# A change to a kernel

A Trainium2 kernel in Tile for eight cores. Each change is traced through the code before it is run; then its result is given, and at the end why.

## The inputs

From the reference program:

~~~python
kernel_name = 'mk_hybrid_d1_jaxref_r4_d764dd'
~~~

The reference program's inputs, by name, type and shape, before any split over the cores:

~~~text
L0_attn_a_x: bfloat16 [2, 2048, 256]
L0_attn_a_W_qkv: bfloat16 [256, 768]
L0_attn_a_b_qkv: bfloat16 [768]
L0_attn_a_ln_w: bfloat16 [256]
L0_attn_a_ln_b: bfloat16 [256]
L0_attn_b_W_q: bfloat16 [256, 256]
L0_attn_b_b_q: bfloat16 [256]
L0_attn_b_W_k: bfloat16 [256, 256]
L0_attn_b_b_k: bfloat16 [256]
L0_attn_b_W_v: bfloat16 [256, 256]
L0_attn_b_b_v: bfloat16 [256]
L0_attn_b_W_o: bfloat16 [256, 256]
L0_attn_b_b_o: bfloat16 [256]
L0_ffn_Wg: bfloat16 [256, 8]
L0_ffn_bg: bfloat16 [8]
L0_ffn_W1: bfloat16 [8, 256, 512]
L0_ffn_b1: bfloat16 [8, 512]
L0_ffn_W2: bfloat16 [8, 512, 256]
L0_ffn_b2: bfloat16 [8, 256]
~~~

## The kernel

This version passes the check below.

~~~python
import ml_dtypes
import numpy as np
import concourse.bass as bass
import concourse.tile as tile
from concourse import mybir
BF = mybir.dt.bfloat16
F32 = mybir.dt.float32
U32 = mybir.dt.uint32
ALU = mybir.AluOpType
ACTF = mybir.ActivationFunctionType
AX = mybir.AxisListType
T = 2048
D = 256
C = 256
E = 8
H = 512
def input_shard_spec():
    return {}
def _tables():
    a = np.arange(128)[:, None]
    b = np.arange(128)[None, :]
    band = ((b >= a - 64) & (b <= a - 1)).astype(np.float32) / 128.0
    tri = np.zeros((128, 128), np.float32)
    tri[:64, :64] = (b >= a)[:64, :64] / 128.0
    ident = np.eye(128, dtype=np.float32)
    blk = (a // 16 == b // 16).astype(np.float32)
    blk17 = np.repeat((a // 16 == np.arange(8)[None, :]).astype(np.float32), 17, axis=1)
    shared = np.concatenate([ident, band, tri, blk, blk17], axis=1).astype(ml_dtypes.bfloat16)
    first = band.copy()
    first[:64] = 0.0
    mask0 = np.stack([first] + [band] * 7)
    n = np.arange(8)[:, None] * C + np.arange(C)[None, :]
    dec = np.exp(-n.astype(np.float64) / T)
    decp = np.ascontiguousarray(dec.reshape(8, 2, 128).transpose(0, 2, 1)).astype(np.float32)
    decp = np.concatenate([decp, (1e-6 / decp.astype(np.float64)).astype(np.float32)], axis=2)
    iota = np.tile(np.arange(8, dtype=np.float32)[None, None, :], (8, 128, 1))
    mine = np.concatenate([decp, iota, mask0.astype(np.float32)], axis=2)
    return shared, np.ascontiguousarray(mine)
def kernel(tc, ins, outs):
    nc = tc.nc
    x = ins["L0_attn_a_x"]
    out = outs[0]
    shared_np, mine_np = _tables()
    shared_d = nc.inline_tensor(shared_np, name="c_shared")
    mine_d = nc.inline_tensor(mine_np, name="c_mine")
    from contextlib import ExitStack
    with ExitStack() as st:
        cp = st.enter_context(tc.sbuf_pool(name="const", bufs=1))
        wp = st.enter_context(tc.sbuf_pool(name="work", bufs=2))
        hp = st.enter_context(tc.sbuf_pool(name="hid", bufs=9))
        ps_h = st.enter_context(tc.psum_pool(name="psh", bufs=2))
        ps_o = st.enter_context(tc.psum_pool(name="pso", bufs=2))
        ps_m = st.enter_context(tc.psum_pool(name="psm", bufs=4))
        nc.scalar.preload_act_table_set("gelu_and_others")
        pid = nc.sync.partition_id()
        row0 = pid * C
        haloff = ((pid + 7) % 8) * C + 192
        xs = [cp.tile([128, 2, D], BF, name=f"xs{b}") for b in range(2)]
        halo = cp.tile([128, D], BF, name="halo")
        wqkv = cp.tile([128, 2, 768], BF, name="wqkv")
        shared = cp.tile([128, 648], BF, name="shared")
        mine = cp.tile([128, 140], F32, name="mine")
        dec, iota, mask0 = mine[:, 0:4], mine[:, 4:12], mine[:, 12:140]
        browa = cp.tile([6, 128], BF, name="browa")
        brow = cp.tile([34, 128], BF, name="brow")
        wg = cp.tile([128, 2, E], BF, name="wg")
        w1 = cp.tile([128, E, 2, H], BF, name="w1")
        w2 = cp.tile([128, E, 4, D], BF, name="w2")
        b2 = cp.tile([128, D], BF, name="b2")
        wraw = cp.tile([128, 4, 2, D], BF, name="wraw")
        bkr = cp.tile([128, D], BF, name="bkr")
        lnw = cp.tile([128, D], BF, name="lnw")
        lnb = cp.tile([128, D], BF, name="lnb")
        bva = cp.tile([128, D], BF, name="bva")
        bvb = cp.tile([128, D], BF, name="bvb")
        bob = cp.tile([128, D], BF, name="bob")
        bgb = cp.tile([128, E], BF, name="bgb")
        warm = cp.tile([128, 256], BF, name="warm")
        nc.vector.memset(warm[:], 0.0)
        nc.vector.memset(bva[:], 0.0)
        nc.vector.memset(bkr[:], 0.0)
        nc.vector.memset(b2[:], 0.0)
        def bcast(name, n, lo=0):
            return ins[name][:].unsqueeze(0)[:, lo : lo + n].broadcast_to([128, n])
        nc.scalar.dma_start(out=shared[:], in_=shared_d[:, :])
        nc.scalar.dma_start(out=browa[0:6, :], in_=ins["L0_attn_a_b_qkv"].rearrange("(j p) -> j p", p=128))
        nc.gpsimd.dma_start(out=bva[0:1, :], in_=ins["L0_attn_a_b_qkv"][512:768].unsqueeze(0))
        nc.gpsimd.dma_start(out=lnb[:], in_=bcast("L0_attn_a_ln_b", D))
        nc.gpsimd.dma_start(out=lnw[:], in_=bcast("L0_attn_a_ln_w", D))
        nc.sync.dma_start(out=xs[0][:], in_=x[0, bass.ds(row0, C), :].rearrange("(n p) d -> p n d", p=128))
        for b in range(2):
            nc.sync.dma_start(out=halo[64 * b : 64 * b + 64, :], in_=x[b, bass.ds(haloff, 64), :])
        nc.sync.dma_start(out=wqkv[:], in_=ins["L0_attn_a_W_qkv"].rearrange("(k p) n -> p k n", p=128))
        nc.sync.dma_start(out=xs[1][:], in_=x[1, bass.ds(row0, C), :].rearrange("(n p) d -> p n d", p=128))
        nc.sync.dma_start(out=mine[:], in_=mine_d[bass.ds(pid, 1), :, :].rearrange("o p f -> p (o f)"))
        nc.sync.dma_start(out=brow[0:32, :], in_=ins["L0_ffn_b1"].rearrange("e (j p) -> (e j) p", p=128))
        nc.sync.dma_start(out=brow[32:34, :], in_=ins["L0_attn_b_b_q"].rearrange("(j p) -> j p", p=128))
        nc.sync.dma_start(out=wg[:], in_=ins["L0_ffn_Wg"].rearrange("(k p) e -> p k e", p=128))
        nc.sync.dma_start(out=bgb[:], in_=bcast("L0_ffn_bg", E))
        for i, nm in enumerate("qkvo"):
            nc.sync.dma_start(out=wraw[:, i], in_=ins["L0_attn_b_W_" + nm].rearrange("(o p) c -> p o c", p=128))
        for e in range(0, E, 2):
            nc.sync.dma_start(
                out=w1[:, e : e + 2], in_=ins["L0_ffn_W1"][e : e + 2].rearrange("e (k p) h -> p e k h", p=128)
            )
            if e == 0:
                nc.sync.dma_start(out=b2[0:8, :], in_=ins["L0_ffn_b2"][:, :])
            nc.sync.dma_start(
                out=w2[:, e : e + 2], in_=ins["L0_ffn_W2"][e : e + 2].rearrange("e (k p) d -> p e k d", p=128)
            )
        nc.sync.dma_start(out=bvb[:], in_=bcast("L0_attn_b_b_v", D))
        nc.sync.dma_start(out=bob[:], in_=bcast("L0_attn_b_b_o", D))
        nc.sync.dma_start(out=bkr[0:1, :], in_=ins["L0_attn_b_b_k"][:].unsqueeze(0))
        ident = shared[:, 0:128]
        band = shared[:, 128:256]
        tri = shared[0:64, 256:320]
        blk = shared[:, 384:512]
        blk17 = shared[:, 512:648]
        row0_ones = cp.tile([128, 128], BF, name="row0_ones")
        nc.vector.memset(row0_ones[:], 0.0)
        nc.vector.memset(row0_ones[0:1, :], 1.0)
        vs = [cp.tile([128, 3, D], BF, name=f"v{i}") for i in range(2)]
        sBs = [cp.tile([128, 128], BF, name=f"sB{i}") for i in range(2)]
        for sb in sBs:
            nc.vector.memset(sb[:], 0.0)
        mhalf = cp.tile([128, 2], F32, name="mhalf")
        nc.vector.memset(mhalf[:], -0.5)
        bvd = cp.tile([128, 2, D], F32, name="bvd")
        def warm_up(n):
            pw = ps_o.tile([128, 256], F32, name="pwarm", tag="o")
            for i in range(n):
                nc.tensor.matmul(pw[:], warm[:, 0:128], warm[:], start=True, stop=True)
        bqk = cp.tile([128, 6], F32, name="bqk")
        bcol = cp.tile([128, 34], F32, name="bcol")
        def bias_cols(dst, src, n):
            pt = ps_h.tile([128, n], BF, name="pt_b", tag="ph")
            nc.tensor.transpose(pt[:], src[:], ident[0:n, 0:n])
            nc.scalar.copy(dst[:], pt[:])
        wT = cp.tile([128, 4, 2, D], BF, name="wT")
        def weight_T():
            def turn(i, pool, tag):
                pt = pool.tile([128, 2, D], BF, name="pt_w", tag=tag)
                for k in range(2):
                    for o in range(2):
                        nc.tensor.transpose(
                            pt[:, k, 128 * o : 128 * o + 128], wraw[:, i, o, 128 * k : 128 * k + 128], ident
                        )
                return pt
            pts = [turn(i, ps_o, "o") for i in range(2)]
            yield
            for i in range(2):
                evac("dve", wT[:, i], pts[i][:])
                yield
            for i in (2, 3):
                evac(("act", "dve")[i - 2], wT[:, i], turn(i, ps_m, "m")[:])
                yield
        def evac(eng, dst, src):
            if eng == "act":
                nc.scalar.copy(dst, src)
            else:
                nc.vector.tensor_copy(dst, src)
        def ln_stats(srcs, tag, fine=False):
            n = len(srcs)
            bs = wp.tile([128, n, 6], F32, name="bs", tag="bs" + tag)
            for i, s in enumerate(srcs):
                nc.vector.bn_stats(bs[:, i], s)
            return ln_close(bs, n, tag, fine)
        def ln_close(bs, n, tag, fine=False):
            mv = wp.tile([128, n, 2], F32, name="mv", tag="mv" + tag)
            rs = wp.tile([128, n], F32, name="rs", tag="rs" + tag)
            for i in range(n):
                nc.vector.bn_aggr(mv[:, i], bs[:, i])
            if fine:
                for i in range(n):
                    nc.vector.tensor_scalar_add(rs[:, i : i + 1], mv[:, i, 1:2], 1e-5)
                for i in range(n):
                    nc.gpsimd.tensor_tensor(rs[:, i : i + 1], rs[:, i : i + 1], mhalf[:, 0:1], ALU.pow)
                return mv, rs
            nc.vector.tensor_scalar_add(rs[:], mv[:, :, 1], 1e-5)
            nc.gpsimd.tensor_tensor(rs[:], rs[:], mhalf[:, 0:n], ALU.pow)
            return mv, rs
        def normalize(dst, src, mv, rs, i):
            nc.vector.tensor_scalar(dst, src, mv[:, i, 0:1], rs[:, i : i + 1], ALU.subtract, ALU.mult)
        xnT = cp.tile([128, 2, 2, 384], BF, name="xnT")
        kTs = [cp.tile([128, 2, 384], BF, name=f"kT{i}") for i in range(2)]
        nc.vector.memset(xnT[:, :, :, 320:384], 0.0)
        for kt in kTs:
            nc.vector.memset(kt[:, :, 320:384], 0.0)
        def halo_ln():
            mv, rs = ln_stats([halo[:]], "h")
            yield
            hn = wp.tile([128, D], BF, name="hn")
            normalize(hn[:], halo[:], mv, rs, 0)
            yield
            pt = ps_m.tile([128, 2, 128], BF, name="pt_h", tag="m")
            for k in range(2):
                nc.tensor.transpose(pt[:, k], hn[:, 128 * k : 128 * k + 128], ident)
            nc.vector.tensor_copy(xnT[:, :, :, 0:64], pt[:].rearrange("p k (b t) -> p k b t", b=2))
            yield
        def transpose2(tile, dst, eng):
            if eng in ("both", "acts"):
                for n in range(2):
                    pt = ps_m.tile([128, 2, 128], BF, name="pt_x", tag="m")
                    for k in range(2):
                        nc.tensor.transpose(pt[:, k], tile(n, k), ident)
                    evac("act" if eng == "acts" or (eng, n) == ("both", 0) else "dve", dst[:, :, 128 * n : 128 * n + 128], pt[:])
            else:
                pt = ps_m.tile([128, 2, 2, 128], BF, name="pt_x", tag="m")
                for n in range(2):
                    for k in range(2):
                        nc.tensor.transpose(pt[:, k, n], tile(n, k), ident)
                evac(eng, dst, pt[:].rearrange("p k n t -> p k (n t)"))
        def ln_T(srcs, dst, tag, eng, split=False, fine=False, on_act=False):
            bs = wp.tile([128, 2, 6], F32, name="bs", tag="bs" + tag)
            nc.vector.bn_stats(bs[:, 0], srcs[0])
            if split:
                yield
            nc.vector.bn_stats(bs[:, 1], srcs[1])
            mv, rs = ln_close(bs, 2, tag, fine)
            if on_act:
                nb = wp.tile([128, 2], F32, name="nb", tag="nb" + tag)
                nc.gpsimd.tensor_scalar(nb[:], mv[:, :, 0], -1.0, None, ALU.mult)
                nc.gpsimd.tensor_tensor(nb[:], nb[:], rs[:], ALU.mult)
            yield
            xns = []
            for n in range(2):
                xn = wp.tile([128, D], BF, name="xn", tag=f"xn{n}{tag}")
                if on_act:
                    nc.scalar.activation(
                        xn[:], srcs[n], ACTF.Identity, bias=nb[:, n : n + 1], scale=rs[:, n : n + 1]
                    )
                else:
                    normalize(xn[:], srcs[n], mv, rs, n)
                xns.append(xn)
            yield
            transpose2(lambda n, k: xns[n][:, 128 * k : 128 * k + 128], dst, eng)
            yield
        x1 = [cp.tile([128, 2, D], F32, name=f"x1_{b}") for b in range(2)]
        sums = cp.tile([128, 2], F32, name="sums")
        def attn_a(b):
            yield from ln_T(
                [xs[b][:, n] for n in range(2)], xnT[:, :, b, 64:320], "a", "acts" if b == 0 else "act",
                split=b == 1, fine=b == 0, on_act=b == 1,
            )
            xlb = wp.tile([128, 2, D], F32, name="xlb")
            def add_lnb():
                for n in range(2):
                    nc.gpsimd.tensor_tensor(xlb[:, n], xs[b][:, n], lnb[:], ALU.add)
            if b == 0:
                add_lnb()
            qT = wp.tile([128, 2, C], BF, name="qT")
            kT = kTs[b]
            def query(j):
                pq = ps_m.tile([128, C], F32, name="pq", tag="m")
                for k in range(2):
                    nc.tensor.matmul(
                        pq[:], wqkv[:, k, 128 * j : 128 * j + 128], xnT[:, k, b, 64:320],
                        start=(k == 0), stop=(k == 1),
                    )
                nc.scalar.activation(qT[:, j], pq[:], ACTF.Identity, bias=bqk[:, j : j + 1])
            def key(j, eng):
                pk = ps_m.tile([128, 320], F32, name="pk", tag="m")
                for k in range(2):
                    nc.tensor.matmul(
                        pk[:], wqkv[:, k, 256 + 128 * j : 384 + 128 * j], xnT[:, k, b, 0:320],
                        start=(k == 0), stop=(k == 1),
                    )
                if eng == "act":
                    nc.scalar.activation(kT[:, j, 0:320], pk[:], ACTF.Identity, bias=bqk[:, 2 + j : 3 + j])
                else:
                    nc.vector.tensor_scalar_add(kT[:, j, 0:320], pk[:], bqk[:, 2 + j : 3 + j])
            if b == 0:
                query(0)
                query(1)
                key(0, "dve")
                key(1, "act")
            else:
                query(0)
                key(0, "act")
                yield
                query(1)
                key(1, "act")
            yield
            v = vs[b]
            def value(n):
                if b == 1 and n < 2:
                    pv = ps_o.tile([128, D], F32, name="pv", tag="o")
                else:
                    pv = ps_m.tile([128, D], F32, name="pv", tag="m")
                for k in range(2):
                    nc.tensor.matmul(
                        pv[:], xnT[:, k, b, 128 * n : 128 * n + 128], wqkv[:, k, 512:768],
                        start=(k == 0), stop=False,
                    )
                nc.tensor.matmul(pv[:], row0_ones[:], bva[:], start=False, stop=True)
                nc.scalar.copy(v[:, n], pv[:])
            value(0)
            if b == 1:
                yield
            value(1)
            yield
            if b == 1:
                add_lnb()
            sAs = []
            for n in range(2):
                sc = ps_m.tile([128, 192], F32, name="sc", tag="m")
                for k in range(2):
                    nc.tensor.matmul(
                        sc[:, 0:128], kT[:, k, 128 * n : 128 * n + 128], qT[:, k, 128 * n : 128 * n + 128],
                        start=(k == 0), stop=(k == 1),
                    )
                for k in range(2):
                    nc.tensor.matmul(
                        sc[:, 128:192], kT[:, k, 128 * n + 128 : 128 * n + 256],
                        qT[:, k, 128 * n + 64 : 128 * n + 128], start=(k == 0), stop=(k == 1),
                    )
                sA = wp.tile([128, 128], BF, name="sA", tag=f"sA{n}")
                sAs.append(sA)
                nc.vector.tensor_tensor(sA[:], sc[:, 0:128], mask0 if n == 0 else band, ALU.mult)
                nc.vector.tensor_tensor(sBs[n][0:64, 64:128], sc[0:64, 128:192], tri, ALU.mult)
            value(2)
            yield
            pos = []
            for n in range(2):
                po = ps_m.tile([128, D], F32, name="po", tag="m")
                nc.tensor.matmul(po[:], sAs[n][:], v[:, n], start=True, stop=False)
                nc.tensor.matmul(po[:], sBs[n][:], v[:, n + 1], start=False, stop=True)
                pos.append(po)
            yield
            mv, rs = ln_stats([po[:] for po in pos], "o", fine=b == 0)
            ts = []
            for n in range(2):
                t = wp.tile([128, D], F32, name="t_o", tag=f"t_o{n}")
                nc.vector.scalar_tensor_tensor(t[:], pos[n][:], mv[:, n, 0:1], lnw[:], ALU.subtract, ALU.mult)
                ts.append(t)
            yield
            for n in range(2):
                nc.vector.scalar_tensor_tensor(
                    x1[b][:, n], ts[n][:], rs[:, n : n + 1], xlb[:, n], ALU.mult, ALU.add,
                    **({"accum_out": sums[:, n : n + 1]} if b == 0 else {}),
                )
            yield
        Gbs = [cp.tile([128, 2, 128], BF, name=f"Gb{i}") for i in range(2)]
        for gb in Gbs:
            nc.vector.memset(gb[:], 0.0)
        class Ffn:
            def __init__(self, i, src, dst):
                self.i = i
                self.src, self.dst, self.h, self.open = src, dst, {}, []
                self.xT = wp.tile([128, 2, C], BF, name="xT")
                self.G = wp.tile([128, 2, 8], F32, name="G")
                self.acc = wp.tile([128, 2, D], F32, name="acc")
            def ln_T_sums(self):
                nm = self.nm = wp.tile([128, 2], F32, name="nm")
                var = wp.tile([128, 2], F32, name="var")
                rs = wp.tile([128, 2], F32, name="rs_s")
                for n in range(2):
                    sq = wp.tile([128, D], BF, name="sq", tag=f"sq{n}")
                    nc.scalar.activation(
                        sq[:], self.src[n], ACTF.Square, bias=sums[:, n : n + 1], scale=-float(D),
                        accum_out=var[:, n : n + 1],
                    )
                yield
                nc.vector.tensor_scalar(nm[:], sums[:], -1.0 / D, None, ALU.mult)
                for n in range(2):
                    nc.vector.tensor_scalar(
                        rs[:, n : n + 1], var[:, n : n + 1], 1.0 / D**3, 1e-5, ALU.mult, ALU.add
                    )
                    nc.gpsimd.tensor_tensor(rs[:, n : n + 1], rs[:, n : n + 1], mhalf[:, 0:1], ALU.pow)
                    yield
                pts = []
                for n in range(2):
                    xn = wp.tile([128, D], BF, name="xn", tag=f"xn{n}f")
                    nc.vector.tensor_scalar(
                        xn[:], self.src[n], nm[:, n : n + 1], rs[:, n : n + 1], ALU.add, ALU.mult
                    )
                    pt = ps_h.tile([128, 2, 128], BF, name="pt_x", tag="ph")
                    for k in range(2):
                        nc.tensor.transpose(pt[:, k], xn[:, 128 * k : 128 * k + 128], ident)
                    pts.append(pt)
                    if n == 0:
                        yield
                for n in range(2):
                    nc.vector.tensor_copy(self.xT[:, :, 128 * n : 128 * n + 128], pts[n][:])
                yield
            def pre(self, eng):
                xT, G = self.xT, self.G
                if self.i == 0:
                    yield from self.ln_T_sums()
                else:
                    yield from ln_T(self.src, xT[:], "f", eng)
                pl = ps_m.tile([128, 2, 8], F32, name="pl", tag="m")
                for n in range(2):
                    for k in range(2):
                        nc.tensor.matmul(
                            pl[:, n], xT[:, k, 128 * n : 128 * n + 128], wg[:, k], start=(k == 0), stop=(k == 1)
                        )
                lg = wp.tile([128, 2, 8], F32, name="lg")
                nc.vector.tensor_tensor(lg[:], pl[:], bgb[:].unsqueeze(1).broadcast_to([128, 2, 8]), ALU.add)
                top = wp.tile([128, 2, 8], F32, name="top")
                idx = wp.tile([128, 2, 8], U32, name="idx")
                d = wp.tile([128, 2, 8], F32, name="d")
                for n in range(2):
                    nc.vector.max(top[:, n], lg[:, n])
                nc.vector.tensor_tensor(d[:], top[:], top[:, :, 0:1].broadcast_to([128, 2, 8]), ALU.subtract)
                for n in range(2):
                    nc.vector.max_index(idx[:, n], top[:, n], lg[:, n])
                idf = wp.tile([128, 2, 2], F32, name="idf")
                nc.vector.tensor_copy(idf[:], idx[:, :, 0:2])
                yield
                th = wp.tile([128, 2, 8], F32, name="th")
                nc.scalar.activation(th[:], d[:], ACTF.Tanh, scale=0.1)
                eq = wp.tile([128, 2, 2, 8], F32, name="eq")
                nc.vector.tensor_tensor(
                    eq[:], iota.unsqueeze(1).unsqueeze(1).broadcast_to([128, 2, 2, 8]),
                    idf[:].unsqueeze(3).broadcast_to([128, 2, 2, 8]), ALU.is_equal,
                )
                ex = wp.tile([128, 2, 8], F32, name="ex")
                nc.vector.tensor_scalar(ex[:], th[:], -1.0, 1.0, ALU.mult, ALU.add)
                nc.vector.reciprocal(ex[:], ex[:])
                nc.vector.tensor_scalar(ex[:], ex[:], 2.0, -1.0, ALU.mult, ALU.add)
                s01 = wp.tile([128, 2], F32, name="s01")
                nc.vector.tensor_tensor(s01[:], ex[:, :, 0], ex[:, :, 1], ALU.add)
                z = wp.tile([128, 2], F32, name="z")
                nc.vector.reduce_sum(z[:], ex[:], axis=AX.X)
                mix = wp.tile([128, 2, 8], F32, name="mix")
                nc.vector.tensor_tensor(
                    mix[:], eq[:, :, 1], ex[:, :, 1:2].broadcast_to([128, 2, 8]), ALU.mult
                )
                den = wp.tile([128, 2], F32, name="den")
                nc.vector.scalar_tensor_tensor(den[:], z[:], 1e-9, s01[:], ALU.mult, ALU.add)
                nc.vector.tensor_tensor(mix[:], mix[:], eq[:, :, 0], ALU.add)
                g = wp.tile([128, 2], F32, name="g")
                nc.vector.reciprocal(g[:], den[:])
                yield
                Gb = Gbs[self.i % 2]
                nc.vector.tensor_tensor(
                    G[:], mix[:], g[:].unsqueeze(2).broadcast_to([128, 2, 8]), ALU.mult
                )
                nc.gpsimd.tensor_copy(Gb[:, :, 0:8], G[:])
                self.Gb = Gb
                yield
            def bias2(self, late=False):
                pg = ps_m.tile([128, 2, 128], BF, name="pg", tag="m")
                for n in range(2):
                    nc.tensor.transpose(pg[:, n], self.Gb[:, n], ident)
                gT = wp.tile([128, 2, 128], BF, name="gT")
                nc.vector.tensor_copy(gT[:], pg[:])
                yield
                pb = ps_m.tile([128, 2, D], F32, name="pb", tag="m")
                for n in range(2):
                    nc.tensor.matmul(pb[:, n], gT[:, n], b2[:], start=True, stop=True)
                if late:
                    nc.vector.tensor_tensor(self.acc[:, 0], self.acc[:, 0], pb[:, 0], ALU.add)
                    nc.vector.tensor_tensor(self.acc[:, 1], self.src[1], pb[:, 1], ALU.add)
                    self.src = [self.src[0], self.acc[:, 1]]
                else:
                    nc.vector.tensor_tensor(self.acc[:], self.acc[:], pb[:], ALU.add)
                yield
            def layer1(self, e, jps=(0, 1)):
                if 0 in jps:
                    self.h[e] = hp.tile([128, 4, C], BF, name="hT")
                hT = self.h[e]
                for jp in jps:
                    if self.i != 1 and (e, jp) == (1, 0):
                        ph = ps_m.tile([128, 2, C], F32, name="ph", tag="m")
                    else:
                        ph = ps_h.tile([128, 2, C], F32, name="ph", tag="ph")
                    for j in range(2):
                        hb = 2 * jp + j
                        for k in range(2):
                            nc.tensor.matmul(
                                ph[:, j], w1[:, e, k, 128 * hb : 128 * hb + 128], self.xT[:, k],
                                start=(k == 0), stop=(k == 1),
                            )
                    for j in range(2):
                        hb = 2 * jp + j
                        nc.scalar.activation(
                            hT[:, hb], ph[:, j], ACTF.Gelu, bias=bcol[:, 4 * e + hb : 4 * e + hb + 1]
                        )
            def layer2(self, e, ns=(0, 1), close=True, pool=None):
                hT = self.h[e]
                if not self.open:
                    if pool is None:
                        self.po = ps_o.tile([128, 2, D], F32, name="po2", tag="o")
                    else:
                        self.po = pool.tile([128, 2, D], F32, name="po2", tag="m")
                for n in ns:
                    for hb in range(4):
                        nc.tensor.matmul(
                            self.po[:, n], hT[:, hb, 128 * n : 128 * n + 128], w2[:, e, hb],
                            start=(hb == 0), stop=(hb == 3),
                        )
                    self.open.append(n)
                if not close:
                    return
                for n in self.open:
                    o = self.dst[n] if e == E - 1 else self.acc[:, n]
                    a = self.src[n] if e == 0 else self.acc[:, n]
                    nc.vector.scalar_tensor_tensor(
                        o, self.po[:, n], self.G[:, n, e : e + 1], a, ALU.mult, ALU.add
                    )
                self.open = []
        x2 = [cp.tile([128, 2, D], F32, name=f"x2_{b}") for b in range(2)]
        x3 = [cp.tile([128, 2, D], F32, name=f"x3_{b}") for b in range(2)]
        x2b = [cp.tile([128, 2, D], F32, name=f"x2b_{b}") for b in range(2)]
        yo = [cp.tile([128, w], BF, name=f"yo_{i}") for i, w in enumerate((2 * D, D, D))]
        every = [cp.tile([128, 8, w], BF, name=f"every{i}") for i, w in enumerate((2 * D, D, D))]
        comp = [cp.tile([128, 2, 17], F32, name=f"comp{b}") for b in range(2)]
        kvall = [cp.tile([128, 8, 34], F32, name=f"kvall{b}") for b in range(2)]
        def attn_b(b, gather):
            xT = wp.tile([128, 2, C], BF, name="xTb")
            yield from ln_T([x2[b][:, n] for n in range(2)], xT[:], "b", "both", split=True)
            vv = wp.tile([128, 2, 2, 129], BF, name="vv")
            for g in range(2):
                nc.gpsimd.tensor_copy(vv[:, :, g, 128:129], dec[:, 0:2].unsqueeze(2))
            for n in range(2):
                nc.gpsimd.tensor_tensor(x2b[b][:, n], x2[b][:, n], bob[:], ALU.add)
            kf = wp.tile([128, 2, D], BF, name="kf")
            for n in range(2):
                pkv = ps_m.tile([128, 2, D], F32, name="pkv", tag="m")
                for k in range(2):
                    nc.tensor.matmul(
                        pkv[:, 0], xT[:, k, 128 * n : 128 * n + 128], wT[:, 1, k, :], start=(k == 0), stop=False
                    )
                nc.tensor.matmul(pkv[:, 0], row0_ones[:], bkr[:], start=False, stop=True)
                for k in range(2):
                    nc.tensor.matmul(
                        pkv[:, 1], xT[:, k, 128 * n : 128 * n + 128], wT[:, 2, k, :], start=(k == 0), stop=(k == 1)
                    )
                nc.scalar.activation(kf[:, n], pkv[:, 0], ACTF.Relu)
                nc.vector.scalar_tensor_tensor(
                    vv[:, n, :, 0:128], pkv[:, 1].rearrange("p (g f) -> p g f", g=2), dec[:, n : n + 1],
                    bvd[:, n].rearrange("p (g f) -> p g f", g=2), ALU.mult, ALU.add,
                )
            yield
            pkk = ps_m.tile([128, 2, 129], F32, name="pkk", tag="m")
            for g in range(2):
                for n in range(2):
                    nc.tensor.matmul(
                        pkk[:, g], kf[:, n, 128 * g : 128 * g + 128], vv[:, n, g], start=(n == 0), stop=(n == 1)
                    )
            tm = wp.tile([128, 2, 128], F32, name="tm")
            nc.vector.tensor_tensor(
                tm[:], pkk[:, :, 0:128], blk.unsqueeze(1).broadcast_to([128, 2, 128]), ALU.mult
            )
            nc.vector.tensor_copy(comp[b][:, :, 16:17], pkk[:, :, 128:129])
            nc.vector.reduce_sum(
                comp[b][:, :, 0:16], tm[:].rearrange("p g (h e) -> p g e h", e=16), axis=AX.X
            )
            gather(b, kvall[b][:], comp[b][:].rearrange("p g e -> p (g e)"))
            yield
            qf = wp.tile([128, 2, C], BF, name="qf")
            for j in range(2):
                pq = ps_m.tile([128, C], F32, name="pqb", tag="m")
                for k in range(2):
                    nc.tensor.matmul(
                        pq[:], wT[:, 0, k, 128 * j : 128 * j + 128], xT[:, k], start=(k == 0), stop=(k == 1)
                    )
                nc.scalar.activation(qf[:, j], pq[:], ACTF.Relu, bias=bcol[:, 32 + j : 33 + j])
            yield
            kv = wp.tile([128, 2, 17], F32, name="kv")
            nc.vector.reduce_sum(
                kv[:].rearrange("p g e -> p (g e)"), kvall[b][:].rearrange("p r f -> p f r"), axis=AX.X
            )
            kvb = wp.tile([128, 2, 136], BF, name="kvb")
            nc.vector.tensor_tensor(
                kvb[:].rearrange("p g (h e) -> p g h e", e=17),
                blk17.rearrange("p (h e) -> p h e", e=17).unsqueeze(1).broadcast_to([128, 2, 8, 17]),
                kv[:].unsqueeze(2).broadcast_to([128, 2, 8, 17]), ALU.mult,
            )
            yield
            obs = []
            for n in range(2):
                pn = ps_m.tile([128, 2, 8, 17], F32, name="pn", tag="m")
                for g in range(2):
                    nc.tensor.matmul(
                        pn[:, g], qf[:, g, 128 * n : 128 * n + 128],
                        kvb[:, g].rearrange("p (h e) -> p h e", e=17), start=True, stop=True,
                    )
                rd = wp.tile([128, 2, 8], F32, name="rd", tag=f"rd{n}")
                nc.vector.tensor_scalar_add(rd[:], pn[:, :, :, 16], dec[:, 2 + n : 3 + n])
                obs.append((pn, rd))
            for n, (pn, rd) in enumerate(obs):
                nc.vector.reciprocal(rd[:], rd[:])
            for n, (pn, rd) in enumerate(obs):
                ob = wp.tile([128, 2, 8, 16], BF, name="ob", tag=f"ob{n}")
                nc.vector.tensor_tensor(
                    ob[:], pn[:, :, :, 0:16], rd[:].unsqueeze(3).broadcast_to([128, 2, 8, 16]), ALU.mult
                )
                obs[n] = ob
            yield
            oT = wp.tile([128, 2, C], BF, name="oT")
            transpose2(lambda n, g: obs[n][:, g].rearrange("p h e -> p (h e)"), oT, "both")
            yield
            for n in range(2):
                po = ps_m.tile([128, D], F32, name="pw", tag="m")
                for g in range(2):
                    nc.tensor.matmul(
                        po[:], oT[:, g, 128 * n : 128 * n + 128], wT[:, 3, g, :], start=(g == 0), stop=(g == 1)
                    )
                nc.vector.tensor_tensor(x3[b][:, n], x2b[b][:, n], po[:], ALU.add)
            yield
        def pair(t):
            return [t[:, n] for n in range(2)]
        def single(fn):
            fn()
            yield
        def bvd_gen():
            for n in range(2):
                nc.gpsimd.tensor_scalar(bvd[:, n], bvb[:], dec[:, n : n + 1], None, ALU.mult)
            yield
        ET = mybir.EngineType
        with tc.collective(
            replica_groups=[list(range(8))],
            shared_outs=[kvall[0][:], kvall[1][:], every[0][:], every[1][:], *[every[2][32 * i : 32 * i + 32] for i in range(4)]],
            sems=8,
        ) as cc, tc.manual_schedule(engines={ET.PE, ET.Activation, ET.DVE, ET.Pool}):
            sems = cc.sems
            def gather(i, dst, src):
                inc = cc.remote_dma_broadcast_einops(dst, src, remote_sem=sems[i], repeat="R p f -> S p R f")
                cc.wait_inc(sems[i], inc, acquire=[dst])
            out1 = out[1].rearrange("(r n p) d -> p r n d", r=8, p=128)
            def ship(i):
                gather(2 + i, every[i][:], yo[i][:])
                if i == 0:
                    nc.sync.dma_start(
                        out=out[0].rearrange("(r n p) d -> p r n d", r=8, p=128),
                        in_=every[0][:].rearrange("p r (n d) -> p r n d", n=2),
                    )
                else:
                    nc.sync.dma_start(out=out1[:, :, 0], in_=every[1][:])
            def ship_last():
                parts = [slice(32 * i, 32 * i + 32) for i in range(4)]
                incs = [
                    cc.remote_dma_broadcast_einops(
                        every[2][h], yo[2][h], remote_sem=sems[4 + i], repeat="R p f -> S p R f"
                    )
                    for i, h in enumerate(parts)
                ]
                for i, h in enumerate(parts):
                    cc.wait_inc(sems[4 + i], incs[i], acquire=[every[2][h]])
                    nc.sync.dma_start(out=out1[h, :, 1], in_=every[2][h])
            yo0 = yo[0][:].rearrange("p (n d) -> p n d", n=2)
            f = [
                Ffn(0, pair(x1[0]), pair(x2[0])),
                Ffn(1, pair(x1[1]), pair(x2[1])),
            ]
            a0, a1, hl = attn_a(0), attn_a(1), halo_ln()
            p = [f[0].pre("both"), f[1].pre("act")]
            w, bd = weight_T(), bvd_gen()
            bb = [attn_b(0, gather), attn_b(1, gather)]
            def go(*gs):
                for g in gs:
                    next(g, None)
            warm_up(25)
            go(a0, hl, a0)
            bias_cols(bqk, browa, 6)
            go(a0, hl, hl, a1, a0, a1, a0, a0, a0)
            bias_cols(bcol, brow, 34)
            go(w, a1, a1, a0, a0, p[0], w, p[0], w, p[0], a1, a1, p[0], a1, p[0], a1)
            side = {}
            def at(i, q, *gs):
                side.setdefault((i, q), []).extend(gs)
            def bias(fi):
                yield from f[fi].bias2(late=fi == 3)
            def pre(fi):
                f.append(Ffn(fi, pair(x3[fi - 2]), pair(yo0) if fi == 2 else [yo[1][:], yo[2][:]]))
                yield from f[fi].pre("both")
            for fi in range(4):
                g = bias(fi)
                at(8 * fi + (4 if fi == 0 else 6), 3 if fi == 0 else 1, g)
                at(8 * fi + (5 if fi == 0 else 7), 2 if fi == 0 else 1, g)
            at(0, 0, p[0])
            at(0, 1, p[0])
            at(1, 0, p[0], a1)
            at(2, 1, a1)
            at(2, 3, a1)
            at(3, 1, a1, w)
            at(3, 3, p[1])
            at(4, 1, p[1])
            at(5, 0, w, bd)
            at(6, 0, p[1])
            at(6, 2, p[1])
            at(7, 0, p[1])
            at(7, 2, p[1])
            for j in range(2):
                i0 = 8 * (j + 1)
                d = (0, 2)[j]
                b = bb[j]
                def rel(r, *gs):
                    at(i0 + 1 + (r - d) // 4, (r - d) % 4, *gs)
                at(i0, 2, b)
                at(i0, 3, b)
                if j == 0:
                    rel(2, b)
                else:
                    at(i0, 1, b)
                rel(5 - j, b)
                if j == 1:
                    rel(4, gates, gates)
                for r in (7 - j, 9 + j, 10 + j, 14, 15 + 2 * j, 19 + j, 21 + j):
                    rel(r, b)
                p.append(pre(2 + j))
                rel(21 + j, p[2 + j])
                rel(26, p[2 + j])
                rel(27, p[2 + j])
                i0 += 8
                at(i0, 0, p[2 + j])
                if j == 0:
                    gates = p[2]
                else:
                    at(i0, 1, p[3])
                    at(i0 + 1, 0, p[3])
            for i in range(32):
                fi, e = divmod(i, 8)
                if e == 0 and fi >= 2:
                    if fi == 3:
                        for q in range(2):
                            f[2].layer2(E - 1, (q,), close=q == 1)
                            f[3].layer1(0, (q,))
                            go(*side.get((i, q), []))
                        ship(0)
                        continue
                    for n in range(2):
                        f[fi - 1].layer2(E - 1, (n,))
                        go(*side.get((i, 2 + n), []))
                    for q in range(2):
                        f[fi].layer1(0, (q,))
                        go(*side.get((i, q), []))
                    continue
                for q in range(4):
                    if q < 2:
                        f[fi].layer1(e, (q,))
                    elif i:
                        fp, ep = divmod(i - 1, 8)
                        if fp < 3 or q == 2:
                            f[fp].layer2(ep, (q - 2,), close=(fp == 3 or q == 3 or ep == E - 1))
                    go(*side.get((i, q), []))
            f[3].layer2(E - 1, (0,))
            ship(1)
            for e in range(E):
                f[3].layer2(e, (1,), pool=ps_m)
            ship_last()
~~~

## The check

Each version is built for the chip and then run in the instruction-level simulator with its race detector on. The run must end, and the outputs must be finite and agree with the reference within bounds. A version can fail by a data race, a semaphore race, a deadlock, NaN or inf, wrong values, a read of memory that it has not written, or a refusal by the build. The simulator fills memory that was never written with NaN and refuses most reads of bytes that still belong to an earlier tile. Tile gives a tile its slot at its first write; tiles of one tag take their slots in the order in which the code first writes them, while other ready work may be reordered; a deadlock over slots is found when the kernel is built.

## Change 1, to the kernel above

~~~diff
--- before.py
+++ after.py
@@ -663,14 +663,15 @@
             def at(i, q, *gs):
                 side.setdefault((i, q), []).extend(gs)
             def bias(fi):
-                yield from f[fi].bias2(late=fi == 3)
+                yield from f[fi].bias2(late=False)
             def pre(fi):
                 f.append(Ffn(fi, pair(x3[fi - 2]), pair(yo0) if fi == 2 else [yo[1][:], yo[2][:]]))
                 yield from f[fi].pre("both")
             for fi in range(4):
                 g = bias(fi)
-                at(8 * fi + (4 if fi == 0 else 6), 3 if fi == 0 else 1, g)
-                at(8 * fi + (5 if fi == 0 else 7), 2 if fi == 0 else 1, g)
+                (i, q), (i2, q2) = (((6, 1), (7, 1)), ((11, 3), (12, 1)), ((19, 2), (19, 3)), ((27, 1), (28, 1)))[fi]
+                at(i, q, g)
+                at(i2, q2, g)
             at(0, 0, p[0])
             at(0, 1, p[0])
             at(1, 0, p[0], a1)
@@ -682,8 +683,8 @@
             at(5, 0, w, bd)
             at(6, 0, p[1])
             at(6, 2, p[1])
-            at(7, 0, p[1])
-            at(7, 2, p[1])
+            at(7, 3, p[1])
+            at(8, 1, p[1])
             for j in range(2):
                 i0 = 8 * (j + 1)
                 d = (0, 2)[j]
@@ -696,9 +697,9 @@
                     rel(2, b)
                 else:
                     at(i0, 1, b)
-                rel(5 - j, b)
+                rel(5, b)
                 if j == 1:
-                    rel(4, gates, gates)
+                    rel(5, gates, gates)
                 for r in (7 - j, 9 + j, 10 + j, 14, 15 + 2 * j, 19 + j, 21 + j):
                     rel(r, b)
                 p.append(pre(2 + j))
@@ -734,11 +735,11 @@
                         f[fi].layer1(e, (q,))
                     elif i:
                         fp, ep = divmod(i - 1, 8)
-                        if fp < 3 or q == 2:
-                            f[fp].layer2(ep, (q - 2,), close=(fp == 3 or q == 3 or ep == E - 1))
+                        if fp < 3 or q == 2 or ep == 0:
+                            f[fp].layer2(ep, (q - 2,), close=((fp == 3 and ep) or q == 3 or ep == E - 1))
                     go(*side.get((i, q), []))
             f[3].layer2(E - 1, (0,))
             ship(1)
-            for e in range(E):
+            for e in range(1, E):
                 f[3].layer2(e, (1,), pool=ps_m)
             ship_last()
~~~

### Trace

1. The diff, hunk by hunk.
   - `bias(fi)` passes `late=False` always. This touches `f[3].acc`, `src` and PSUM tile `pb` (tag "m").
   - The places of the two bias stages become (6,1),(7,1); (11,3),(12,1); (19,2),(19,3); (27,1),(28,1).
   - The last two stages of `p[1]` move from (7,0),(7,2) to (7,3),(8,1). They write `th`, `ex`, `mix`, `G` and `Gbs[1]`.
   - `rel(5 - j, b)` becomes `rel(5, b)`, and `rel(4, gates, gates)` becomes `rel(5, gates, gates)`. These are stages of `bb[1]` and of `p[2]`, and they write `f[2].G` and `Gbs[0]`.
   - In the main loop, `f[3].layer2(0, ...)` runs for q=3 as well, and closes there.
   - The tail loop is `range(1, E)`, on `ps_m`.

2. `late=False` for f[3]. The branch is `nc.vector.tensor_tensor(self.acc[:], self.acc[:], pb[:], ALU.add)`, so both halves of `acc` must already hold data. Does half 1 hold data at (28,1)? At i=25, `divmod(24, 8)` gives fp=3, ep=0. At q=2, close is `(True and 0) or False or False`, which is false, and `open` becomes [0]. At q=3, `ep == 0` admits the call and `q == 3` closes it. The loop over `open` = [0,1] writes `acc[:, 0]` and `acc[:, 1]` from `src`. Half 1 is written three trips before the bias addition, so the new branch has its operand.

3. The PSUM tile for that call. `po2` is [128,2,256] fp32, 2048 bytes, one bank. Group n=0 has issued all four matmuls before n=1 issues `start=True`. That start clears bits and not data, so half 0 keeps its finished sum. Both halves are then read by VectorE. The bank carries the two groups one after the other, which is sound.

4. The tail, e=1..7 with ns=(1,). At e=1, `a = self.src[n] if e == 0 else self.acc[:, n]` picks `acc[:, 1]`, which holds src + expert 0 + bias. At e=7, `o` is `dst[1]` = `yo[2]`. Expert 0 is counted once: at i=25 and not again in the tail. For n=0, trips i=25..31 give ep 0..6, and the call after the loop gives ep 7. The sums are complete. The `hid` tiles: `f[3].h[0]` is now last read at i=25, earlier than before, so pressure on the 9 slots falls.

5. Bias stages against `Gb` and `acc`.
   - f[0]: `Gb` is set by the sixth and last stage of its gates early in the run, and (6,1) follows. `acc` exists from (1,3), and the last read by `layer2(7)` is at i=8. In order.
   - f[1]: `acc` is written at (9,3), and the bias runs at (11,3),(12,1), before i=16. In order, provided step 6 places `Gb` earlier.
   - f[3]: `Gbs[1]` was last read by f[1] at (11,3), and its own gates finish at (25,0). In order.

6. `p[1]` stages. `pre("act")` with i=1 goes through `ln_T` without split: stats, normalize, transpose (three yields), then logits, tanh and mix, and G (three more). The calls are (3,3), (4,1), (6,0), (6,2), (7,3), (8,1). `xT` is written at (6,0), and `f[1].layer1(0)` reads it at (8,0). `G` is written at (8,1). The first reader outside that stage is `f[1].layer2(0)`, which closes at (9,3). Six calls, six stages, and G precedes its reader.

7. `p[2]` stages, where the same question is put. `pre(2)` builds the `Ffn` in its first call and has the same six stages. For j=0, i0=8 and d=0:
   - `rel(21)` lands at 9 + 5 = 14, q 1, and does stats.
   - `rel(26)` lands at (15,2) and does normalize.
   - `rel(27)` lands at (15,3) and does transpose into `xT`.
   - `at(16, 0, p[2])` does logits, `max` and `max_index`.
   
   Four stages are done; the tanh stage and the G stage remain. They are the pair `gates, gates`.

8. Where does that pair land? For j=1, i0=16 and d=2. `rel(r)` is `at(i0 + 1 + (r - d) // 4, (r - d) % 4, ...)`. Before, r=4 gave 2//4=0 and 2%4=2, so (17,2). Now r=5 gives 3//4=0 and 3%4=3, so (17,3). No other entry advances `p[2]`: the warm-up `go` lines name only `p[0]`, and `at(i0, 1, p[3])` concerns `p[3]`.

9. What happens at i=17? fi=2, e=1, so the special branch for e==0 is not taken. At q=2, `f[2].layer2(0, (0,), close=False)` fills `po2` half 0 and returns, then side (17,2) runs, now without the gates. At q=3, `f[fp].layer2(ep, (q - 2,), close=...)` runs with fp=2, ep=0 and close true. It emits for n=0,1 `nc.vector.scalar_tensor_tensor(o, self.po[:, n], self.G[:, n, e : e + 1], a, ALU.mult, ALU.add)`. Only after that comes `go(*side.get((i, q), []))`, which runs the two gate stages, whose `nc.vector.tensor_tensor(G[:], mix[:], g[:]...)` is the sole writer of `f[2].G`.

10. Could something order the write ahead of the read? The block is `tc.manual_schedule` over PE, Activation, DVE and Pool, and both instructions are on `nc.vector`. Dependencies follow traced order, so the later write is held behind the earlier read rather than ahead of it. `self.G = wp.tile([128, 2, 8], F32, name="G")` only declares the tile; its slot comes at its first write, which is the very instruction that follows. The read therefore meets a tile with no written bytes. With `bufs=2` the third G would share with f[0]'s, so even a slot given early would hold bytes belonging to an earlier tile. The pointer scalar for expert 0 of f[2] is invalid on every schedule.

11. Remaining moves. `rel(5, b)` puts the matching `bb[1]` stage at (17,3). The next `bb[1]` stage is `rel(6)`, 4//4=1, so (18,0), and the order of its generator is kept. Bias f[2] at (19,2),(19,3) finds `self.Gb` set by (17,3) and `acc` written. Neither adds a fault.

12. Weighing. The late-bias removal, the f[3] close and the `p[1]` shift hold together. The moved `gates, gates` pair puts the write of `f[2].G` after the two VectorE instructions that use it as the scalar. This is certain and does not depend on timing. The forecast is a read of never-written memory, met when the tile is read without a writer. NaN in the values or a refusal over the unplaced tile would be other faces of the same fault, and both are ranked lower.

Verdict before the run: it reads memory that it has not written, or goes out of bounds (chance of passing: 3 in 100).

### Result

The version read memory that it had not written, or went out of bounds.

~~~text
concourse.bass_interp.WorkerFailure: Worker process crashed during simulation: 1 (exit code 1), 2 (exit code 1), 3 (exit code 1), 4 (exit code 1), 5 (exit code 1), 6 (exit code 1), 7 (exit code 1), 8 (exit code 1)
Worker 1 raised RuntimeError: Attempt to read data for sbuf tensor G_1096 (id: 173) accessed memory that's potentially conflicting with
- G_221 (line 351, id: 62)
(The other workers' errors are in this exception's `raised`, and on stderr.)
~~~

## Trying a fix

Steps 9 and 10 found this. G_1096 is `f[2].G`, read before its write; G_221, likely `f[0].G`, is the earlier tile on that slot. Only `rel(5, gates, gates)` is at fault. The G stage must precede the close at (17,3), so the pair returns to (17,2).

~~~diff
--- before.py
+++ after.py
@@ -700,5 +700,5 @@
                 rel(5, b)
                 if j == 1:
-                    rel(5, gates, gates)
+                    rel(4, gates, gates)
                 for r in (7 - j, 9 + j, 10 + j, 14, 15 + 2 * j, 19 + j, 21 + j):
                     rel(r, b)
~~~

The pair runs at (17,2), after a call that only fills `po2` half 0 and before the closing call, so `f[2].G` has its writer first. The third `G` tile takes its slot after the last read of `f[0].G` at i=8. `rel(5, b)` stays, since `bb[1]` only has its fourth stage there and its fifth at (18,0). A fault hidden in the moved bias stages or the tail remains possible, but their counts and tiles agree. Chance of passing: 93 in 100.

The patched version passed the check.

The run confirms that the order of `f[2].G` is cured: the writer again precedes both readers, and the message is gone; the patched version was not run on a chip. The patch gives up one moved line, the later place of the gate pair, and keeps the rest. The pair could also go to (17,0) or (17,1), since the stage before it runs at (16,0). The kept hunks passed together; none was tested alone.

## Why change 1 failed

The rule that decides the case is that for most reads, a VectorE scalar operand's among them, the tile must be written in the code before it is read. It comes from the stated check. Before the change, `rel(4, gates, gates)` kept it: at (17,2) `layer2` had returned at `if not close`, so no instruction had yet read `f[2].G`.

A chip would be harmed (not run): nothing in the code puts the write first, so expert 0 of `f[2]` would be scaled by whatever the slot holds, likely `f[0]`'s gates.

The trace in hindsight. The forecast was right. Step 9 decided it, with the placement from step 8. Step 5 is false where it says of f[0] "`Gb` is set by the sixth and last stage of its gates". `f[0]` uses `ln_T_sums`, which yields five times, so `G` and `Gb` come in the eighth stage, at (1,0); its conclusion stands, as (6,1) is later. Step 10 calls the first write of `f[2].G` "the very instruction that follows"; the instructions of the tanh stage come between, and the write is still after both reads. Step 12 led with never-written memory; the message names another tile's bytes, the sharing that step 10 described. The patched version, which keeps the other moves, bears out step 12 on `late=False`, the `f[3]` close and the `p[1]` shift together, and for the simulator only.

To carry over. When a generator stage is moved to another place in a hand-written schedule, find the tile it writes and check whether that place runs before or after the call that first reads the tile, including within the same quarter trip.
